# Cross-attention, two-expert feed-forward, masked attention and int8-quantized linear layer

A Trainium2 kernel in Tile, and a series of changes to it. Each change is traced through the code, then its result is given.

The kernel works on 16 batches of 112 rows, in four groups of four batches; the rows stay in the SBUF tiles `xs[b]` from load to output. For each group, `attention` runs 16-head cross-attention in pairs of heads, while `kv_step` prepares the context, keys and values of later steps; `ffn` then applies a shared and two routed expert layers, and `attention2` a second, masked attention over the context. TensorE does products and transposes into PSUM, ScalarE and VectorE evacuate them and do softmax and normalisation, and GpSimd does elementwise side work. After the last group, a maximum over all rows sets the quantization scale, and a final loop rounds to integers, multiplies by the int8 weight and stores. Tiles come from pools in which one tag shares a fixed number of slots, and the dependencies recorded on those tiles order the engines and the DMAs.

## The inputs

The reference program's inputs, by name, type and shape:

~~~text
x: float32 [16, 112, 256]
ctx_1024: float32 [16, 375, 256]
mask_BxS_bk1: bool [16, 112]
L0_xattn_Wq: float32 [256, 1024]
L0_xattn_Wk: float32 [256, 1024]
L0_xattn_Wv: float32 [256, 1024]
L0_xattn_Wo: float32 [1024, 256]
L0_xattn_bo: float32 [256]
L0_ffn_gate_w: float32 [2, 256]
L0_ffn_w1: float32 [2, 256, 1024]
L0_ffn_b1: float32 [2, 1024]
L0_ffn_w2: float32 [2, 1024, 256]
L0_ffn_b2: float32 [2, 256]
L0_ffn_sw1: float32 [256, 1024]
L0_ffn_sb1: float32 [1024]
L0_ffn_sw2: float32 [1024, 256]
L0_ffn_sb2: float32 [256]
L1_ffn_weight_int8: int8 [256, 256]
L1_ffn_weight_scale: float32 [256, 1]
L1_ffn_bias: float32 [256]
~~~

## The kernel

This version passes the check below.

~~~python
from contextlib import ExitStack
import concourse.bass as bass
import concourse.tile as tile
from concourse import bass_isa, mybir
from concourse._compat import with_exitstack
from concourse.masks import make_identity
F32 = mybir.dt.float32
I32 = mybir.dt.int32
BF16 = mybir.dt.bfloat16
I8 = mybir.dt.int8
U8 = mybir.dt.uint8
AF = mybir.ActivationFunctionType
ALU = mybir.AluOpType
AX = mybir.AxisListType
PSUM = bass.MemoryType.PSUM
P = 128
B, S, D = 16, 112, 256
SK = 375
KC, NKC = 125, 3
H, DH = 16, 64
INNER = H * DH
HID = 1024
DC = D // P
MC = INNER // P
FC = HID // P
GB = 4
NG = B // GB
GT = GB * S
EPS_LN = 1e-5
EPS_Q = 1e-5
NEG_BIG = 1e9
QSCALE = DH ** -0.5
ESCALE = D ** -0.5
ROUND = 1.5 * 2.0**23
RSQRT_SEED = 0x5F3759DF
@with_exitstack
def tile_kernel(
    ctx: ExitStack,
    tc: tile.TileContext,
    x,
    ctx_in,
    mask_t,
    wq,
    wk,
    wv,
    wo,
    bo,
    gate_wt,
    w1,
    b1_t,
    w2,
    b2_t,
    sw1,
    sb1_t,
    sw2,
    sb2_t,
    wi8_t,
    wscale,
    bias,
    out,
):
    nc = tc.nc
    wpool = ctx.enter_context(tc.tile_pool(name="weights", bufs=1))
    const = ctx.enter_context(tc.tile_pool(name="const", bufs=1))
    xpool = ctx.enter_context(tc.tile_pool(name="x", bufs=1))
    ctxp = ctx.enter_context(tc.tile_pool(name="ctx", bufs=5))
    act = ctx.enter_context(tc.tile_pool(name="act", bufs=1))
    tmp = ctx.enter_context(tc.tile_pool(name="tmp", bufs=2))
    small = ctx.enter_context(tc.tile_pool(name="small", bufs=4))
    ps_sc = ctx.enter_context(tc.tile_pool(name="ps_sc", bufs=2, space=PSUM))
    ps_tp = ctx.enter_context(tc.tile_pool(name="ps_tp", bufs=2, space=PSUM))
    ps_gen = ctx.enter_context(tc.tile_pool(name="ps_gen", bufs=2, space=PSUM))
    def psum(pool, tag, name):
        return pool.tile([P, 512], F32, tag=tag, name=name)
    xs = []
    for b in range(B):
        xs.append(xpool.tile([S, D], F32, tag=f"x{b}", name=f"x{b}"))
    def load_x(g):
        for b in range(g * GB, (g + 1) * GB):
            nc.sync.dma_start(out=xs[b], in_=x[b])
    ctx_nat = {}
    def load_ctx(b):
        t = ctxp.tile([KC, NKC, D], F32, tag="ctx_nat", name=f"ctx{b}")
        nc.sync.dma_start(out=t, in_=ctx_in[b].rearrange("(c p) d -> p c d", p=KC))
        ctx_nat[b] = t
    def weight(src, name, dma, parts=1):
        rows, cols = src.shape
        t = wpool.tile([P, rows // P, cols], F32, tag=name, name=name)
        view = src.rearrange("(c p) n -> p c n", p=P)
        step = cols // parts
        for i in range(parts):
            sl = slice(i * step, (i + 1) * step)
            dma.dma_start(out=t[:, :, sl], in_=view[:, :, sl])
        return t
    load_x(0)
    load_ctx(0)
    wk_sb = weight(wk, "wk", nc.sync, 2)
    wv_sb = weight(wv, "wv", nc.sync, 2)
    wq_sb = weight(wq, "wq", nc.gpsimd, 2)
    ident = const.tile([P, P], F32, tag="ident", name="ident")
    make_identity(nc, ident)
    ident16 = const.tile([P, P], BF16, tag="ident16", name="ident16")
    nc.vector.tensor_copy(ident16, ident)
    def row_to_all(src, name):
        t = const.tile([S, D], F32, tag=name, name=name)
        nc.gpsimd.dma_start(out=t, in_=src.partition_broadcast(S))
        return t
    def small_const(src, name, dtype=F32):
        t = const.tile(list(src.shape), dtype, tag=name, name=name)
        nc.gpsimd.dma_start(out=t, in_=src)
        return t
    bo_bc = row_to_all(bo, "bo")
    wo_sb = weight(wo, "wo", nc.gpsimd)
    gw_sb = small_const(gate_wt, "gate")
    b1_sb = small_const(b1_t, "b1")
    sb1_sb = small_const(sb1_t, "sb1")
    b2_sb = small_const(b2_t, "b2")
    sb2_sb = small_const(sb2_t, "sb2")
    mask_sb = small_const(mask_t, "mask", I32)
    sw1_sb = weight(sw1, "sw1", nc.gpsimd)
    sw2_sb = weight(sw2, "sw2", nc.gpsimd)
    w1_sb = [None, None]
    w2_sb = [None, None]
    for e in (1, 0):
        w1_sb[e] = weight(w1[e], f"w1_{e}", nc.gpsimd)
        w2_sb[e] = weight(w2[e], f"w2_{e}", nc.gpsimd)
    ws_bc = row_to_all(wscale, "wscale")
    bias_bc = row_to_all(bias, "bias")
    wi8_sb = tmp.tile([P, DC, D // 4], I32, tag="m1", name="wi8")
    nc.gpsimd.dma_start(out=wi8_sb, in_=wi8_t.rearrange("(c p) n -> p c n", p=P))
    for g in range(1, NG):
        load_x(g)
    b2sum = const.tile([P, DC], F32, tag="b2sum", name="b2sum")
    nc.vector.tensor_tensor(b2sum, b2_sb[:, 0, :], b2_sb[:, 1, :], ALU.add)
    nc.vector.tensor_tensor(b2sum, b2sum, sb2_sb, ALU.add)
    negb = const.tile([S, B], F32, tag="negb", name="negb")
    nc.vector.tensor_scalar(negb, mask_sb.bitcast(U8), 1.0, NEG_BIG, ALU.subtract, ALU.mult)
    wi_sb = const.tile([P, DC, D], BF16, tag="wi", name="wi")
    nc.vector.tensor_copy(wi_sb, wi8_sb.bitcast(I8))
    def rsqrt(v, n, name):
        y = small.tile([S, n], F32, tag=f"rs_y{n}", name=f"y_{name}")
        t = small.tile([S, n], F32, tag=f"rs_t{n}", name=f"t_{name}")
        nc.vector.tensor_scalar(
            y.bitcast(I32), v.bitcast(I32), 1, None, ALU.logical_shift_right
        )
        nc.vector.tensor_scalar(
            y.bitcast(I32), y.bitcast(I32), -1.0, float(RSQRT_SEED), ALU.mult, ALU.add
        )
        for _ in range(4):
            nc.vector.tensor_tensor(t, y, y, ALU.mult)
            nc.vector.scalar_tensor_tensor(t, t, -0.5, v, ALU.mult, ALU.mult)
            nc.vector.scalar_tensor_tensor(y, t, 1.5, y, ALU.add, ALU.mult)
        return y
    def stats(bs, name, pool=None):
        n = len(bs)
        mv = (pool or small).tile([S, n, 2], F32, tag=f"mv{n}" if pool is None else name, name=f"mv_{name}")
        for i, b in enumerate(bs):
            st = small.tile([S, 6], F32, tag="bn", name=f"bn_{name}_{i}")
            nc.vector.bn_stats(st, xs[b])
            nc.vector.bn_aggr(mv[:, i, :], st)
        v = small.tile([S, n], F32, tag=f"var{n}", name=f"var_{name}")
        nc.vector.tensor_scalar(v, mv[:, :, 1], EPS_LN, None, ALU.add)
        return mv, rsqrt(v, n, name)
    def normalize(dst, b, mean, rstd):
        nc.vector.tensor_scalar(dst, xs[b], mean, rstd, ALU.subtract, ALU.mult)
    def layernorm(b, name):
        mv, rstd = stats([b], name)
        xn = tmp.tile([S, D], F32, tag="xn", name=f"xn_{name}")
        normalize(xn, b, mv[:, 0, 0:1], rstd[:, 0:1])
        return xn
    def transposed(dst, src, name):
        pt = psum(ps_gen, "gen", f"pt_{name}")
        for c in range(DC):
            nc.tensor.transpose(
                pt[:, c * S : (c + 1) * S], src[:, c * P : (c + 1) * P], ident[:S, :S]
            )
        nc.scalar.copy(dst, pt[:, : DC * S].rearrange("p (c s) -> p c s", c=DC))
    ctxT = {}
    kT = {}
    vv = {}
    def make_ctxT(b):
        t = ctxp.tile([P, DC, SK], F32, tag="ctxT", name=f"ctxT{b}")
        for dc in range(DC):
            pt = psum(ps_gen, "gen", f"pc_{b}_{dc}")
            for c in range(NKC):
                nc.tensor.transpose(
                    pt[:, c * KC : (c + 1) * KC],
                    ctx_nat[b][:, c, dc * P : (dc + 1) * P],
                    ident[:KC, :KC],
                )
            nc.vector.tensor_copy(t[:, dc, :], pt[:, :SK])
        ctxT[b] = t
    def make_kT(b, m):
        pk = psum(ps_gen, "gen", f"pk_{b}_{m}")
        for dc in range(DC):
            nc.tensor.matmul(
                pk[:, :SK],
                wk_sb[:, dc, m * P : (m + 1) * P],
                ctxT[b][:, dc, :],
                start=(dc == 0),
                stop=(dc == DC - 1),
            )
        t = act.tile([P, SK], F32, tag="kT", name=f"kT_{b}_{m}", bufs=3)
        nc.scalar.copy(t, pk[:, :SK])
        kT[b, m] = t
    def make_v(b, half, c):
        if c == 0:
            vv[b, half] = act.tile([KC, NKC, 512], F32, tag="v", name=f"v_{b}_{half}", bufs=2)
        pv = psum(ps_gen, "gen", f"pv_{b}_{half}_{c}")
        for dc in range(DC):
            nc.tensor.matmul(
                pv[:KC, :],
                ctxT[b][:, dc, c * KC : (c + 1) * KC],
                wv_sb[:, dc, half * 512 : (half + 1) * 512],
                start=(dc == 0),
                stop=(dc == DC - 1),
            )
        nc.vector.tensor_copy(vv[b, half][:, c, :], pv[:KC, :])
    qT = {}
    def make_q(g):
        xT = act.tile([P, DC, GT], F32, tag="xT0", name=f"xT0_{g}")
        bs = range(g * GB, (g + 1) * GB)
        mv, rstd = stats(bs, f"l0_{g}")
        for i, b in enumerate(bs):
            xn = tmp.tile([S, D], F32, tag="xn", name=f"xn0_{b}")
            normalize(xn, b, mv[:, i, 0:1], rstd[:, i : i + 1])
            transposed(xT[:, :, i * S : (i + 1) * S], xn, f"x0_{b}")
            nc.gpsimd.tensor_tensor(xs[b], xs[b], bo_bc, ALU.add)
        for m in range(MC):
            pq = psum(ps_gen, "gen", f"pq_{g}_{m}")
            for dc in range(DC):
                nc.tensor.matmul(
                    pq[:, :GT],
                    wq_sb[:, dc, m * P : (m + 1) * P],
                    xT[:, dc, :],
                    start=(dc == 0),
                    stop=(dc == DC - 1),
                )
            t = act.tile([P, GT], F32, tag="qT", name=f"qT_{g}_{m}", bufs=MC + 1)
            if m % 2:
                nc.vector.tensor_scalar(t, pq[:, :GT], QSCALE, None, ALU.mult)
            else:
                nc.scalar.mul(t, pq[:, :GT], QSCALE)
            qT[g, m] = t
    def scores(b, m):
        g, i = divmod(b, GB)
        sc = ps_sc.tile([P, 2, 512], F32, tag="sc", name=f"sc_{b}_{m}")
        for j in range(2):
            r = slice(j * DH, (j + 1) * DH)
            nc.tensor.matmul(
                sc[:S, j, :SK],
                qT[g, m][r, i * S : (i + 1) * S],
                kT[b, m][r, :],
                start=True,
                stop=True,
            )
        nmax = small.tile([S, 2], F32, tag="nmax", name=f"nmax_{b}_{m}")
        nc.vector.tensor_reduce(nmax, sc[:S, :, :SK], AX.X, ALU.max, negate=True)
        den = small.tile([S, 2], F32, tag="den", name=f"den_{b}_{m}")
        ps = []
        for j in range(2):
            p = tmp.tile([S, SK], F32, tag="p", name=f"p_{b}_{m}_{j}", bufs=4)
            nc.scalar.activation(
                p, sc[:S, j, :SK], AF.Exp, bias=nmax[:, j : j + 1], accum_out=den[:, j : j + 1]
            )
            ps.append(p)
        rden = small.tile([S, 2], F32, tag="rden", name=f"rden_{b}_{m}")
        nc.vector.reciprocal(rden, den)
        for j in range(2):
            nc.gpsimd.tensor_scalar(ps[j], ps[j], rden[:, j : j + 1], None, ALU.mult)
        return ps
    def probs_T(p, name, on_act):
        pt = psum(ps_tp, "tp", f"pp_{name}")
        for c in range(NKC):
            nc.tensor.transpose(
                pt[:KC, c * S : (c + 1) * S], p[:, c * KC : (c + 1) * KC], ident[:S, :S]
            )
        t = tmp.tile([KC, NKC * S], F32, tag="pT", name=f"pT_{name}", bufs=4)
        if on_act:
            nc.scalar.copy(t, pt[:KC, : NKC * S])
        else:
            nc.vector.tensor_copy(t, pt[:KC, : NKC * S])
        return t
    oT = {}
    def weighted(b, m, pTs):
        if m == 0:
            oT[b] = tmp.tile([P, MC, S], F32, tag="oT", name=f"oT_{b}")
        half, q = divmod(m, 4)
        pa = psum(ps_tp, "tp", f"pa_{b}_{m}")
        for c in range(NKC):
            for j in range(2):
                nc.tensor.matmul(
                    pa[j * DH : (j + 1) * DH, :S],
                    vv[b, half][:, c, q * P + j * DH : q * P + (j + 1) * DH],
                    pTs[j][:, c * S : (c + 1) * S],
                    start=(c == 0),
                    stop=(c == NKC - 1),
                )
        nc.vector.tensor_copy(oT[b][:, m, :], pa[:, :S])
    ffn_in = {}
    def attention_out(b):
        g, i = divmod(b, GB)
        po = psum(ps_gen, "gen", f"po_{b}")
        for m in range(MC):
            nc.tensor.matmul(
                po[:S, :D], oT[b][:, m, :], wo_sb[:, m, :], start=(m == 0), stop=(m == MC - 1)
            )
        nc.vector.tensor_tensor(xs[b], po[:S, :D], xs[b], ALU.add)
        if i == 0:
            ffn_in[g] = [
                act.tile([P, DC, GT], F32, tag=f"ffn_x{k}", name=f"ffn_x{k}_{g}") for k in range(2)
            ]
        xT, m1T = ffn_in[g]
        sl = slice(i * S, (i + 1) * S)
        xn = layernorm(b, f"l1_{b}")
        transposed(xT[:, :, sl], xn, f"x1_{b}")
        pg = psum(ps_gen, "gen", f"pg_{b}")
        for dc in range(DC):
            nc.tensor.matmul(
                pg[:S, :2], xT[:, dc, sl], gw_sb[:, dc, :], start=(dc == 0), stop=(dc == DC - 1)
            )
        gs = small.tile([S, 2], F32, tag="gs", name=f"gs_{b}")
        nc.vector.tensor_copy(gs, pg[:S, :2])
        second = small.tile([S, 1], F32, tag="second", name=f"second_{b}")
        nc.vector.tensor_tensor(second, gs[:, 1:2], gs[:, 0:1], ALU.is_gt)
        m1 = tmp.tile([S, D], F32, tag="m1", name=f"m1_{b}")
        nc.gpsimd.tensor_scalar(m1, xn, second, None, ALU.mult)
        transposed(m1T[:, :, sl], m1, f"m1_{b}")
    def attention(g):
        pending = None
        done = None
        for b in range(g * GB, (g + 1) * GB):
            for m in range(MC):
                i = b * MC + m
                ps = scores(b, m)
                pTs = None
                if pending is not None:
                    pTs = [probs_T(pending[2][j], f"{pending[0]}_{pending[1]}_{j}", j == 0) for j in range(2)]
                kv_step(i)
                if pending is not None:
                    weighted(pending[0], pending[1], pTs)
                    if pending[1] == MC - 1:
                        done = pending[0]
                if m == 1 and done is not None:
                    attention_out(done)
                    done = None
                pending = (b, m, ps)
        b, m, ps = pending
        weighted(b, m, [probs_T(ps[j], f"{b}_{m}_{j}", j == 0) for j in range(2)])
        attention_out(b)
    def kv_step(i):
        b, m = divmod(i, MC)
        if m == 0 and b + 1 < B:
            load_ctx(b + 1)
        if m == 3 and b + 1 < B:
            make_ctxT(b + 1)
        if i + 2 < B * MC:
            make_kT(*divmod(i + 2, MC))
        if m % 4 and m // 4 + 2 * b + 1 < 2 * B:
            bb, half = divmod(m // 4 + 2 * b + 1, 2)
            make_v(bb, half, m % 4 - 1)
    def ffn(g):
        xT, m1T = ffn_in[g]
        acc = ps_sc.tile([P, 2, 512], F32, tag="sc", name=f"acc_{g}")
        steps = []
        for k, (src, wa, ba, wb) in enumerate(
            (
                (xT, sw1_sb, sb1_sb, sw2_sb),
                (m1T, w1_sb[1], b1_sb[:, 1, :], w2_sb[1]),
                (xT, w1_sb[0], b1_sb[:, 0, :], w2_sb[0]),
            )
        ):
            for f in range(FC):
                steps.append((k, f, src, wa, ba, wb))
        def second_layer(n, hT):
            k, f, _, _, _, wb = steps[n]
            for dc in range(DC):
                nc.tensor.matmul(
                    acc[:, dc, :GT],
                    wb[:, f, dc * P : (dc + 1) * P],
                    hT,
                    start=(n == 0),
                    stop=(n == len(steps) - 1),
                )
        before = None
        for n, (k, f, src, wa, ba, wb) in enumerate(steps):
            if k == 2 and f == 0:
                nc.gpsimd.tensor_tensor(xT, xT, m1T, ALU.subtract)
            ph = psum(ps_gen, "gen", f"ph_{g}_{n}")
            for dc in range(DC):
                nc.tensor.matmul(
                    ph[:, :GT],
                    wa[:, dc, f * P : (f + 1) * P],
                    src[:, dc, :],
                    start=(dc == 0),
                    stop=(dc == DC - 1),
                )
            hT = tmp.tile([P, GT], F32, tag="hT", name=f"hT_{g}_{n}", bufs=3)
            if n % 2:
                nc.vector.tensor_scalar(hT, ph[:, :GT], ba[:, f : f + 1], 0.0, ALU.add, ALU.max)
            else:
                nc.scalar.activation(hT, ph[:, :GT], AF.Relu, bias=ba[:, f : f + 1])
            if before is not None:
                second_layer(n - 1, before)
            before = hT
        second_layer(len(steps) - 1, before)
        yT = []
        for dc in range(DC):
            t = tmp.tile([P, GT], F32, tag="hT", name=f"yT_{g}_{dc}", bufs=3)
            nc.scalar.activation(t, acc[:, dc, :GT], AF.Identity, bias=b2sum[:, dc : dc + 1])
            yT.append(t)
        for i in range(GB):
            b = g * GB + i
            py = psum(ps_gen, "gen", f"py_{b}")
            for dc in range(DC):
                nc.tensor.transpose(
                    py[:S, dc * P : (dc + 1) * P], yT[dc][:, i * S : (i + 1) * S], ident
                )
            nc.vector.tensor_tensor(xs[b], py[:S, :D], xs[b], ALU.add)
    amax = const.tile([S, B], F32, tag="amax", name="amax")
    norms = []
    def attention2(g):
        bs = range(g * GB, (g + 1) * GB)
        mv, rstd = stats(bs, f"l2_{g}")
        es = {}
        rdens = {}
        for i, b in enumerate(bs):
            xn = tmp.tile([S, D], F32, tag="xn", name=f"xn2_{b}")
            normalize(xn, b, mv[:, i, 0:1], rstd[:, i : i + 1])
            xT = tmp.tile([P, DC, S], F32, tag="xT2", name=f"xT2_{b}")
            transposed(xT, xn, f"x2_{b}")
            pe = psum(ps_gen, "gen", f"pe_{b}")
            for dc in range(DC):
                nc.tensor.matmul(
                    pe[:S, :SK], xT[:, dc, :], ctxT[b][:, dc, :], start=(dc == 0), stop=(dc == DC - 1)
                )
            e = tmp.tile([S, SK], F32, tag="p", name=f"e_{b}", bufs=4)
            nc.vector.tensor_scalar(e, pe[:S, :SK], ESCALE, negb[:, b : b + 1], ALU.mult, ALU.add)
            nmax = small.tile([S, 1], F32, tag="nmax2", name=f"nmax2_{b}")
            nc.vector.tensor_reduce(nmax, e, AX.X, ALU.max, negate=True)
            den = small.tile([S, 1], F32, tag="den2", name=f"den2_{b}")
            nc.scalar.activation(e, e, AF.Exp, bias=nmax, accum_out=den)
            rden = small.tile([S, 1], F32, tag="rden2", name=f"rden2_{b}")
            nc.vector.reciprocal(rden, den)
            es[b] = e
            rdens[b] = rden
        for b in bs:
            aT = probs_T(es[b], f"l2_{b}", b % 2 == 0)
            pa = psum(ps_gen, "gen", f"pa2_{b}")
            for c in range(NKC):
                nc.tensor.matmul(
                    pa[:S, :D],
                    aT[:, c * S : (c + 1) * S],
                    ctx_nat[b][:, c, :],
                    start=(c == 0),
                    stop=(c == NKC - 1),
                )
            nc.vector.scalar_tensor_tensor(xs[b], pa[:S, :D], rdens[b], xs[b], ALU.mult, ALU.add)
        mv, y = stats(bs, f"l3_{g}", const)
        rstd = const.tile([S, GB], F32, tag=f"rstd3_{g}", name=f"rstd3_{g}")
        nc.vector.tensor_copy(rstd, y)
        norms.append((mv, rstd))
        for i, b in enumerate(bs):
            xn = tmp.tile([S, D], F32, tag="xn", name=f"xn3_{b}")
            normalize(xn, b, mv[:, i, 0:1], rstd[:, i : i + 1])
            nc.vector.tensor_reduce(
                amax[:, b : b + 1], xn, AX.X, ALU.max, apply_absolute_value=True
            )
    make_q(0)
    make_ctxT(0)
    make_kT(0, 0)
    make_kT(0, 1)
    for c in range(NKC):
        make_v(0, 0, c)
    for g in range(NG):
        attention(g)
        if g + 1 < NG:
            make_q(g + 1)
        ffn(g)
        attention2(g)
    amax1 = const.tile([S, 1], F32, tag="amax1", name="amax1")
    nc.vector.tensor_reduce(amax1, amax, AX.X, ALU.max)
    xscale = const.tile([S, 1], F32, tag="xscale", name="xscale")
    nc.gpsimd.partition_all_reduce(xscale, amax1, S, bass_isa.ReduceOp.max)
    nc.vector.tensor_scalar(xscale, xscale, 1.0 / 127.0, EPS_Q, ALU.mult, ALU.max)
    rscale = const.tile([S, 1], F32, tag="rscale", name="rscale")
    nc.vector.reciprocal(rscale, xscale)
    for pair in range(B // 2):
        pf = psum(ps_gen, "gen", f"pf_{pair}")
        for j in range(2):
            b = 2 * pair + j
            g, i = divmod(b, GB)
            mv, rstd = norms[g]
            xn = tmp.tile([S, D], F32, tag="xn", name=f"xn4_{b}")
            normalize(xn, b, mv[:, i, 0:1], rstd[:, i : i + 1])
            nc.vector.tensor_scalar(xn, xn, rscale, 127.0, ALU.mult, ALU.min)
            nc.vector.tensor_scalar(xn, xn, -128.0, ROUND, ALU.max, ALU.add)
            xi = tmp.tile([S, D], BF16, tag="xi", name=f"xi_{b}")
            nc.vector.tensor_scalar(xi, xn, ROUND, None, ALU.subtract)
            pt = ps_tp.tile([P, DC * S], BF16, tag="tp", name=f"pt_xi_{b}")
            for c in range(DC):
                nc.tensor.transpose(
                    pt[:, c * S : (c + 1) * S], xi[:, c * P : (c + 1) * P], ident16[:S, :S]
                )
            xiT = tmp.tile([P, DC * S], BF16, tag="xiT", name=f"xiT_{b}")
            nc.scalar.copy(xiT, pt)
            for c in range(DC):
                nc.tensor.matmul(
                    pf[:S, j * D : (j + 1) * D],
                    xiT[:, c * S : (c + 1) * S],
                    wi_sb[:, c, :],
                    start=(c == 0),
                    stop=(c == DC - 1),
                )
            nc.gpsimd.tensor_tensor(xs[b], xs[b], bias_bc, ALU.add)
        for j in range(2):
            b = 2 * pair + j
            y = tmp.tile([S, D], F32, tag="m1", name=f"y_{b}")
            nc.vector.scalar_tensor_tensor(
                y, pf[:S, j * D : (j + 1) * D], xscale, ws_bc, ALU.mult, ALU.mult
            )
            nc.gpsimd.tensor_tensor(y, y, xs[b], ALU.add)
            nc.sync.dma_start(out=out[b], in_=y)
def kernel(**inputs):
    import numpy as np
    import concourse.bacc as bacc
    from concourse.bass_utils import run_bass_kernel_spmd
    def columns(a, lead):
        a = a.reshape(*lead, -1, P)
        return np.moveaxis(a, -1, 0)
    a = {k: np.asarray(v) for k, v in inputs.items()}
    laid = {
        "x": a["x"],
        "ctx": a["ctx_1024"],
        "mask_t": a["mask_BxS_bk1"].T,
        "wq": a["L0_xattn_Wq"],
        "wk": a["L0_xattn_Wk"],
        "wv": a["L0_xattn_Wv"],
        "wo": a["L0_xattn_Wo"],
        "bo": a["L0_xattn_bo"],
        "gate_wt": columns(a["L0_ffn_gate_w"], (2,)).transpose(0, 2, 1),
        "w1": a["L0_ffn_w1"],
        "b1_t": columns(a["L0_ffn_b1"], (2,)),
        "w2": a["L0_ffn_w2"],
        "b2_t": columns(a["L0_ffn_b2"], (2,)),
        "sw1": a["L0_ffn_sw1"],
        "sb1_t": columns(a["L0_ffn_sb1"], ()),
        "sw2": a["L0_ffn_sw2"],
        "sb2_t": columns(a["L0_ffn_sb2"], ()),
        "wi8_t": a["L1_ffn_weight_int8"].T,
        "wscale": a["L1_ffn_weight_scale"].reshape(-1),
        "bias": a["L1_ffn_bias"],
    }
    nc = bacc.Bacc("TRN2", target_bir_lowering=False, num_devices=1)
    arrays, args = {}, []
    for name, v in laid.items():
        v = np.ascontiguousarray(v)
        if v.dtype.itemsize == 1:
            v = v.view(np.int32)
        arrays[f"in_{name}"] = v
        args.append(
            nc.dram_tensor(f"in_{name}", v.shape, mybir.dt.from_np(v.dtype), kind="ExternalInput").ap()
        )
    out = nc.dram_tensor("out_0", (B, S, D), F32, kind="ExternalOutput").ap()
    with tile.TileContext(nc) as tc:
        tile_kernel(tc, *args, out)
    r = run_bass_kernel_spmd(nc, [arrays], core_ids=[0])
    return r.results[0]["out_0"]
~~~

## The check

Each version is built for the chip and then run in the instruction-level simulator with its race detector on. The run must end, and the outputs must be finite and agree with the reference within bounds. A version can fail by a data race (a PSUM bank conflict among them), a semaphore race, a deadlock, NaN or inf, wrong values, a read of memory that it has not written, or a refusal by the build. The simulator fills memory that was never written with NaN and refuses most reads of bytes that still belong to an earlier tile. Tile gives a tile its slot at its first write; tiles of one tag take their slots in the order in which the code first writes them, while other ready work may be reordered; a deadlock over slots is found when the kernel is built.

## Change 1, to the kernel above

~~~diff
--- before.py
+++ after.py
@@ -116,7 +116,7 @@
     sb1_sb = small_const(sb1_t, "sb1")
     b2_sb = small_const(b2_t, "b2")
     sb2_sb = small_const(sb2_t, "sb2")
-    mask_sb = small_const(mask_t, "mask", I32)
+    mask_sb = small_const(mask_t, "mask", U8)
     sw1_sb = weight(sw1, "sw1", nc.gpsimd)
     sw2_sb = weight(sw2, "sw2", nc.gpsimd)
     w1_sb = [None, None]
@@ -126,7 +126,7 @@
         w2_sb[e] = weight(w2[e], f"w2_{e}", nc.gpsimd)
     ws_bc = row_to_all(wscale, "wscale")
     bias_bc = row_to_all(bias, "bias")
-    wi8_sb = tmp.tile([P, DC, D // 4], I32, tag="m1", name="wi8")
+    wi8_sb = tmp.tile([P, DC, D], I8, tag="m1", name="wi8")
     nc.gpsimd.dma_start(out=wi8_sb, in_=wi8_t.rearrange("(c p) n -> p c n", p=P))
     for g in range(1, NG):
         load_x(g)
@@ -134,9 +134,9 @@
     nc.vector.tensor_tensor(b2sum, b2_sb[:, 0, :], b2_sb[:, 1, :], ALU.add)
     nc.vector.tensor_tensor(b2sum, b2sum, sb2_sb, ALU.add)
     negb = const.tile([S, B], F32, tag="negb", name="negb")
-    nc.vector.tensor_scalar(negb, mask_sb.bitcast(U8), 1.0, NEG_BIG, ALU.subtract, ALU.mult)
+    nc.vector.tensor_scalar(negb, mask_sb, 1.0, NEG_BIG, ALU.subtract, ALU.mult)
     wi_sb = const.tile([P, DC, D], BF16, tag="wi", name="wi")
-    nc.vector.tensor_copy(wi_sb, wi8_sb.bitcast(I8))
+    nc.vector.tensor_copy(wi_sb, wi8_sb)
     def rsqrt(v, n, name):
         y = small.tile([S, n], F32, tag=f"rs_y{n}", name=f"y_{name}")
         t = small.tile([S, n], F32, tag=f"rs_t{n}", name=f"t_{name}")
@@ -555,8 +555,8 @@
     arrays, args = {}, []
     for name, v in laid.items():
         v = np.ascontiguousarray(v)
-        if v.dtype.itemsize == 1:
-            v = v.view(np.int32)
+        if v.dtype == np.bool_:
+            v = v.view(np.uint8)
         arrays[f"in_{name}"] = v
         args.append(
             nc.dram_tensor(f"in_{name}", v.shape, mybir.dt.from_np(v.dtype), kind="ExternalInput").ap()
~~~

The change declares the mask and the int8 weight as U8 and I8 tiles and DRAM inputs, dropping the int32 views and bitcasts. Two things are to be checked: whether the host loop gives `in_mask_t` and `in_wi8_t` dtypes and shapes that match the tiles `mask_sb` and `wi8_sb`, and whether the vector instructions writing `negb` and `wi_sb` read the same byte values as before.

On the host, the bool mask takes the branch `if v.dtype == np.bool_:` and becomes uint8 with its shape kept, [112, 16]. The int8 weight skips the branch and stays int8, [256, 256]. `mybir.dt.from_np(v.dtype)` declares each input so. `small_const(mask_t, "mask", U8)` takes `src.shape`, so `mask_sb` is [112, 16] U8; the view `"(c p) n -> p c n"` makes the weight [128, 2, 256], the shape of `wi8_sb`. Both DMAs join equal dtypes and shapes. `wi8_sb` needs 512 bytes per partition, inside the 1024-byte slots of `m1`.

`negb` is [112, 16], so its `tensor_scalar` reads one U8 byte per output: 0 gives -1e9 and 1 gives 0, the bytes that `bitcast(U8)` exposed over four int32 words. `wi_sb` is [128, 2, 256], and `tensor_copy` reads 512 signed bytes per partition in the order `bitcast(I8)` gave. The Trainium skill, page "VectorE: DVE Perf Modes", says integer operands are converted to FP32, exact below 2^24; BF16 holds -128 to 127 exactly.

Verdict: it passes the check.

Result: the version passed the check.

## Change 2, on top of change 1

~~~diff
--- before.py
+++ after.py
@@ -126,8 +126,9 @@
         w2_sb[e] = weight(w2[e], f"w2_{e}", nc.gpsimd)
     ws_bc = row_to_all(wscale, "wscale")
     bias_bc = row_to_all(bias, "bias")
-    wi8_sb = tmp.tile([P, DC, D], I8, tag="m1", name="wi8")
+    wi8_sb = const.tile([P, DC, D], I8, tag="wi8", name="wi8")
     nc.gpsimd.dma_start(out=wi8_sb, in_=wi8_t.rearrange("(c p) n -> p c n", p=P))
+    load_ctx(1)
     for g in range(1, NG):
         load_x(g)
     b2sum = const.tile([P, DC], F32, tag="b2sum", name="b2sum")
~~~

The change moves `wi8_sb` into its own tag of pool `const` and adds a call `load_ctx(1)` during setup. Two things are to be checked: whether the five `ctx_nat` slots suffice for every tile written, given that `kv_step` also calls `load_ctx(b + 1)`, and whether the SBUF has room for `wi8` as a permanent tile.

Setup now writes two `ctx_nat` tiles, batch 0 and batch 1. At `i` = 0, `kv_step` calls `load_ctx(1)` again and rebinds `ctx_nat[1]` to a third tile with the same data. `make_ctxT(1)` runs at `m == 3`, after the rebinding, so the earlier copy has no reader and its slot is released once its DMA write is done. `attention(0)` then loads batches 2, 3 and 4. Batches 0 to 3 stay live until `attention2(0)` reads them; with batch 4 that makes five live tiles, and batch 4 takes the freed slot. Later groups hold four batches and, except in the last group, the next one.

`wi8` is [128, 2, 256] I8, 512 bytes per partition. With slots padded to 32 bytes, the pools take 81920 (`weights`), 6112 (`const`, with `wi8`), 16384 (`x`), 30400 (`ctx`), 43680 (`act`), 31744 (`tmp`) and 2176 (`small`) bytes. The sum is 212416. The Trainium skill, page "SBUF — State Buffer", gives about 208 KiB usable, 212992 bytes, so the permanent tile fits.

Verdict: it passes the check.

Result: the version passed the check.

## Change 3, on top of change 2

~~~diff
--- before.py
+++ after.py
@@ -166,7 +166,7 @@
         nc.vector.tensor_scalar(dst, xs[b], mean, rstd, ALU.subtract, ALU.mult)
     def layernorm(b, name):
         mv, rstd = stats([b], name)
-        xn = tmp.tile([S, D], F32, tag="xn", name=f"xn_{name}")
+        xn = tmp.tile([S, D], F32, tag="xn", name=f"xn_{name}", bufs=3)
         normalize(xn, b, mv[:, 0, 0:1], rstd[:, 0:1])
         return xn
     def transposed(dst, src, name):
@@ -223,7 +223,7 @@
         bs = range(g * GB, (g + 1) * GB)
         mv, rstd = stats(bs, f"l0_{g}")
         for i, b in enumerate(bs):
-            xn = tmp.tile([S, D], F32, tag="xn", name=f"xn0_{b}")
+            xn = tmp.tile([S, D], F32, tag="xn", name=f"xn0_{b}", bufs=3)
             normalize(xn, b, mv[:, i, 0:1], rstd[:, i : i + 1])
             transposed(xT[:, :, i * S : (i + 1) * S], xn, f"x0_{b}")
             nc.gpsimd.tensor_tensor(xs[b], xs[b], bo_bc, ALU.add)
@@ -426,7 +426,7 @@
         es = {}
         rdens = {}
         for i, b in enumerate(bs):
-            xn = tmp.tile([S, D], F32, tag="xn", name=f"xn2_{b}")
+            xn = tmp.tile([S, D], F32, tag="xn", name=f"xn2_{b}", bufs=3)
             normalize(xn, b, mv[:, i, 0:1], rstd[:, i : i + 1])
             xT = tmp.tile([P, DC, S], F32, tag="xT2", name=f"xT2_{b}")
             transposed(xT, xn, f"x2_{b}")
@@ -462,7 +462,7 @@
         nc.vector.tensor_copy(rstd, y)
         norms.append((mv, rstd))
         for i, b in enumerate(bs):
-            xn = tmp.tile([S, D], F32, tag="xn", name=f"xn3_{b}")
+            xn = tmp.tile([S, D], F32, tag="xn", name=f"xn3_{b}", bufs=3)
             normalize(xn, b, mv[:, i, 0:1], rstd[:, i : i + 1])
             nc.vector.tensor_reduce(
                 amax[:, b : b + 1], xn, AX.X, ALU.max, apply_absolute_value=True
@@ -492,7 +492,7 @@
             b = 2 * pair + j
             g, i = divmod(b, GB)
             mv, rstd = norms[g]
-            xn = tmp.tile([S, D], F32, tag="xn", name=f"xn4_{b}")
+            xn = tmp.tile([S, D], F32, tag="xn", name=f"xn4_{b}", bufs=3)
             normalize(xn, b, mv[:, i, 0:1], rstd[:, i : i + 1])
             nc.vector.tensor_scalar(xn, xn, rscale, 127.0, ALU.mult, ALU.min)
             nc.vector.tensor_scalar(xn, xn, -128.0, ROUND, ALU.max, ALU.add)
~~~

The change passes `bufs=3` at the allocations of `xn` in `layernorm`, `make_q`, `attention2` and the final loop. Two things are to be checked: whether the SBUF has room for three `xn` slots beside the tiles of the other pools, and whether every allocation under tag `xn` in pool `tmp` names the same slot count.

Pools are opened in the order `weights`, `const`, `x`, `ctx`, `act`, `tmp`, `small`. With slots padded to 32 bytes, the first five take 81920, 6112 (512 of it `wi8`), 16384, 30400 and 43680 bytes per partition. In the version it starts from, `tmp` takes 31744. An `xn` slot is [112, 256] F32, 1024 bytes, so the third one raises `tmp` to 32768. The six pools then hold 211264 bytes.

`small` has 17 tags, from `rs_y4` to `rden2`. The largest tile, `mv4`, is [112, 4, 2] F32, 32 bytes, so every slot is 32 bytes, and four slots of 17 tags need 2176. The Trainium skill, page "SBUF — State Buffer", gives about 208 KiB usable, 212992 bytes, which leaves at most 1728. `small` does not fit, and the build refuses it.

The counts themselves agree: `layernorm`, `make_q`, `xn2_{b}`, `xn3_{b}` and `xn4_{b}` are all five allocations of the tag, and each names `bufs=3`. The fault is space alone.

Verdict: the build refuses it.

Result: the version was refused by the build.

~~~text
ValueError: Not enough space for pool "small" with 2.125 kb per partition, max_allocated=0 in MemoryType.SB. There was 1.53125 kb per partition left
  Pool allocated at kernel.py:69
  line 567, in kernel: tile_kernel(tc, *args, out)
~~~
